# A change to a kernel

A Trainium2 kernel in Tile. Each change is traced through the code before it is run; then its result is given, and at the end why.

## The inputs

The reference program's inputs, by name, type and shape:

~~~text
x: float32 [16, 128, 512]
ctx_1024: float32 [16, 2048, 512]
L0_xattn_wq: float32 [512, 512]
L0_xattn_bq: float32 [512]
L0_xattn_wk: float32 [512, 512]
L0_xattn_bk: float32 [512]
L0_xattn_wv: float32 [512, 512]
L0_xattn_bv: float32 [512]
L0_xattn_wo: float32 [512, 512]
L0_xattn_bo: float32 [512]
L0_attn_in_proj_w: float32 [2048, 512]
L0_attn_conv_w: float32 [1024, 4]
L0_attn_conv_b: float32 [1024]
L0_attn_x_proj_w: float32 [64, 1024]
L0_attn_dt_proj_w: float32 [1024, 32]
L0_attn_dt_proj_b: float32 [1024]
L0_attn_A_log: float32 [1024, 16]
L0_attn_D: float32 [1024]
L0_attn_out_proj_w: float32 [512, 1024]
L0_attn_mlp_w1: float32 [2048, 512]
L0_attn_mlp_b1: float32 [2048]
L0_attn_mlp_w2: float32 [512, 2048]
L0_attn_mlp_b2: float32 [512]
L0_attn_norm1_w: float32 [512]
L0_ffn_cond: float32 [4, 2048, 256]
L0_ffn_mask: float32 [4, 2048]
L0_ffn_W_shared: float32 [512, 512]
L0_ffn_W_expert: float32 [512, 512]
L0_ffn_W_gate: float32 [512, 7]
L0_ffn_bias: float32 [512]
~~~

## The kernel

This version passes the check below. Parts that the changes do not touch are left out, as marked.

~~~python
from contextlib import ExitStack
import concourse.bass as bass
import concourse.tile as tile
from concourse import mybir
from concourse._compat import with_exitstack
from concourse.masks import make_identity
FP = mybir.dt.float32
AF = mybir.ActivationFunctionType
ALU = mybir.AluOpType
AX = mybir.AxisListType
PSUM = bass.MemoryType.PSUM
DRAM = bass.MemoryType.DRAM
P = 128
B, NQ, D, S = 16, 128, 512, 2048
H, HD = 16, 32
KC = D // P
SB = S // 512
DI, DS, DTR = 1024, 16, 32
EC = DI // P
DFF = 2048
FC = DFF // P
GB = 2
GT = GB * NQ
MB = 4
MT = MB * NQ
NE = 7
NH = 4
@with_exitstack
# ... lines 29 to 35 stand in the diff
    def const_in(name, shape):
        t = const.tile(shape, FP, tag=name, name=name)
        nc.gpsimd.dma_start(t, a[name])
        return t
    def row_in(pool, name):
        t = pool.tile([P, D], FP, tag=name, name=name)
        nc.gpsimd.dma_start(t, a[name].partition_broadcast(P))
        return t
    eps5 = const.tile([P, 1], FP, tag="eps5", name="eps5")
# ... lines 45 to 52 stand in the diff
    def moments(pool, dst, src):
        st = pool.tile([P, 6], FP, tag="st", name="st", bufs=4)
        nc.vector.bn_stats(st, src)
        nc.vector.bn_aggr(dst, st)
    def inv_sqrt(dst, src, eps):
        nc.scalar.activation(dst, src, AF.Sqrt, bias=eps)
        nc.vector.reciprocal(dst, dst)
    def mean_square(pool, dst, m):
# ... lines 61 to 145 stand in the diff
                        heads(ps)[:, oc, :],
                        wq[:, kc, oc * P : (oc + 1) * P],
                        xnT[:, kc, :],
                        start=(kc == 0),
                        stop=(kc == KC - 1),
                    )
            qT = pool.tile([P, KC, P], FP, tag="qT", name=f"qT{b}")
            for oc in range(KC):
                nc.scalar.activation(
                    qT[:, oc, :],
                    heads(ps)[:, oc, :],
                    AF.Identity,
                    bias=bq[:, oc : oc + 1],
# ... lines 159 to 535 stand in the diff
        ps_o = es.enter_context(tc.tile_pool(name="ps_o3", bufs=4, space=PSUM))
        ps_g = es.enter_context(tc.tile_pool(name="ps_g", bufs=1, space=PSUM))
        def fcon_in(name, shape):
            t = fcon.tile(shape, FP, tag=name, name=name)
            nc.gpsimd.dma_start(t, a[name])
            return t
        normw = row_in(fcon, "normw")
        b1 = fcon_in("b1", [P, FC])
        w2 = fcon_in("w2", [P, FC, D])
        b2 = row_in(fcon, "b2")
        wsh = fcon_in("wsh", [P, KC, D])
        wex = fcon_in("wex", [P, KC, D])
        wg = fcon_in("wg", [P, KC, NE])
        fbias = row_in(fcon, "fbias")
        ms = fcon.tile([P, B], FP, tag="ms", name="ms")
        mean_square(fcon, ms, mvz)
        inv_sqrt(rstd, ms, eps6)
        def hidden(m):
            zT = pool.tile([P, KC, MT], FP, tag="mT", name="mT", bufs=1)
            for i in range(MB):
                b = m * MB + i
                nc.vector.scalar_tensor_tensor(
                    xr[b], xr[b], rstd[:, b : b + 1], normw, ALU.mult, ALU.mult
                )
                ps = ps_w.tile([P, KC, P], FP, tag="ps", name="ps_mt")
                for kc in range(KC):
                    nc.tensor.transpose(ps[:, kc, :], xr[b][:, kc * P : (kc + 1) * P], ident)
                nc.vector.tensor_copy(zT[:, :, i * NQ : (i + 1) * NQ], ps)
            hs = []
            for fc in range(FC):
                ps = ps_w.tile([P, MT], FP, tag="ps", name="ps_h")
                for kc in range(KC):
                    nc.tensor.matmul(
                        ps,
                        w1[fc // 4][:, kc, (fc % 4) * P : (fc % 4 + 1) * P],
                        zT[:, kc, :],
# ... lines 572 to 574 left out
                t = pool.tile([P, MT], FP, tag="hs", name=f"hs{m}_{fc}", bufs=18)
                nc.scalar.activation(t, ps, AF.Gelu, bias=b1[:, fc : fc + 1])
                hs.append(t)
            return hs
        def second(m, hs):
            x1 = pool.tile([P, MB, D], FP, tag="x1", name="x1", bufs=1)
            nc.sync.dma_start(
                x1, x1d[m * MB : (m + 1) * MB].rearrange("b q d -> q b d")
            )
            mv2 = pool.tile([P, MB, 2], FP, tag="mv2", name="mv2")
            for i in range(MB):
                b = m * MB + i
                ps = ps_o.tile([P, D], FP, tag="o", name="ps_mlp")
                for fc in range(FC):
                    nc.tensor.matmul(
                        ps,
                        hs[fc][:, i * NQ : (i + 1) * NQ],
# ... lines 592 to 595 left out
                nc.gpsimd.tensor_tensor(xr[b], xr[b], b2, ALU.add)
                nc.vector.tensor_tensor(xr[b], xr[b], ps, ALU.add)
                moments(pool, mv2[:, i, :], xr[b])
            r2 = pool.tile([P, MB], FP, tag="r2", name="r2")
            mean_square(pool, r2, mv2)
            inv_sqrt(r2, r2, eps6)
            for i in range(MB):
                b = m * MB + i
                nc.vector.scalar_tensor_tensor(
                    xr[b], xr[b], r2[:, i : i + 1], normw, ALU.mult, ALU.mult
                )
                nc.vector.tensor_tensor(xr[b], xr[b], x1[:, i, :], ALU.add)
                moments(pool, mv2[:, i, :], xr[b])
            r3 = pool.tile([P, MB], FP, tag="r3", name="r3")
            inv_sqrt(r3, mv2[:, :, 1], eps5)
            return mv2, r3
        def experts(m, mv2, r3):
            pg = ps_g.tile([P, MB, NE], FP, tag="g", name="ps_g")
            fT = pool.tile([P, KC, MT], FP, tag="mT", name="fT", bufs=1)
            for i in range(MB):
                b = m * MB + i
                xf = pool.tile([P, D], FP, tag="xf", name="xf")
                nc.vector.tensor_scalar(
                    xf, xr[b], mv2[:, i, 0:1], r3[:, i : i + 1], ALU.subtract, ALU.mult
                )
                ps = ps_w.tile([P, KC, P], FP, tag="ps", name="ps_ft")
                for kc in range(KC):
                    nc.tensor.transpose(ps[:, kc, :], xf[:, kc * P : (kc + 1) * P], ident)
                nc.vector.tensor_copy(fT[:, :, i * NQ : (i + 1) * NQ], ps)
                for kc in range(KC):
                    nc.tensor.matmul(
                        pg[:, i, :],
                        fT[:, kc, i * NQ : (i + 1) * NQ],
# ... lines 629 to 633 left out
            nc.vector.tensor_reduce(gm, pg, AX.X, ALU.max)
            sc = pool.tile([P, MB, 8], FP, tag="sc", name="sc")
            nc.vector.memset(sc, 0.0)
            nc.vector.tensor_tensor(
                sc[:, :, 0:NE], pg, gm.to_broadcast([P, MB, NE]), ALU.subtract
            )
            nc.scalar.activation(sc[:, :, 0:NE], sc[:, :, 0:NE], AF.Exp)
            gs = pool.tile([P, MB, 1], FP, tag="gs", name="gs")
            nc.vector.tensor_reduce(gs, sc[:, :, 0:NE], AX.X, ALU.add)
            nc.vector.reciprocal(gs, gs)
            nc.vector.tensor_tensor(
                sc[:, :, 0:NE], sc[:, :, 0:NE], gs.to_broadcast([P, MB, NE]), ALU.mult
# ... lines 646 to 649 left out
            nc.vector.tensor_tensor(gs, top[:, :, 0:1], top[:, :, 1:2], ALU.add)
            nc.vector.reciprocal(gs, gs)
            nc.vector.tensor_tensor(
                top[:, :, 0:2], top[:, :, 0:2], gs.to_broadcast([P, MB, 2]), ALU.mult
            )
            nc.vector.tensor_tensor(gs, top[:, :, 0:1], top[:, :, 1:2], ALU.add)
            for i in range(MB):
                b = m * MB + i
                cols = slice(i * NQ, (i + 1) * NQ)
                pe = ps_o.tile([P, D], FP, tag="o", name="ps_e")
                psh = ps_o.tile([P, D], FP, tag="o", name="ps_sh")
                for ps, w in ((pe, wex), (psh, wsh)):
                    for kc in range(KC):
                        nc.tensor.matmul(
                            ps, fT[:, kc, cols], w[:, kc, :], start=(kc == 0), stop=(kc == KC - 1)
                        )
                r = pool.tile([P, D], FP, tag="res", name="res")
                nc.gpsimd.tensor_tensor(xr[b], xr[b], fbias, ALU.add)
                nc.vector.scalar_tensor_tensor(r, pe, gs[:, i, :], xr[b], ALU.mult, ALU.add)
                nc.vector.tensor_tensor(r, r, psh, ALU.add)
                nc.sync.dma_start(out[b], r)
        hs = hidden(0)
        for m in range(B // MB):
            norms = second(m, hs)
            if m + 1 < B // MB:
                hs = hidden(m + 1)
            experts(m, *norms)
def _layout(x, ctx_1024, **w):
    import numpy as np
    def rows(m):
        return m.reshape(-1, P, m.shape[1]).transpose(1, 0, 2)
    def chan(v):
        return v.reshape(-1, P).T
    def quarters(m):
        return np.stack([rows(m[:, i * 512 : (i + 1) * 512]) for i in range(4)])
    xa = {k[len("L0_xattn_") :]: v for k, v in w.items() if k.startswith("L0_xattn_")}
    sm = {k[len("L0_attn_") :]: v for k, v in w.items() if k.startswith("L0_attn_")}
# ... lines 687 to 732 left out
~~~

## The check

Each version is built for the chip and then run in the instruction-level simulator with its race detector on. The run must end, and the outputs must be finite and agree with the reference within bounds. A version can fail by a data race, a semaphore race, a deadlock, NaN or inf, wrong values, a read of memory that it has not written, or a refusal by the build. The simulator fills memory that was never written with NaN and refuses most reads of bytes that still belong to an earlier tile. Tile gives a tile its slot at its first write; tiles of one tag take their slots in the order in which the code first writes them, while other ready work may be reordered; a deadlock over slots is found when the kernel is built.

## Change 1, to the kernel above

~~~diff
--- before.py
+++ after.py
@@ -29,7 +29,6 @@
 def perceiver_layer(ctx: ExitStack, tc: tile.TileContext, a: dict, out: bass.AP):
     nc = tc.nc
     const = ctx.enter_context(tc.tile_pool(name="const", bufs=1))
-    wpool = ctx.enter_context(tc.tile_pool(name="wpool", bufs=4))
     dram = ctx.enter_context(tc.tile_pool(name="dram", bufs=1, space=DRAM))
     ident = const.tile([P, P], FP, tag="ident", name="ident")
     make_identity(nc, ident)
@@ -45,8 +44,9 @@
     nc.gpsimd.memset(eps5, 1e-5)
     eps6 = const.tile([P, 1], FP, tag="eps6", name="eps6")
     nc.gpsimd.memset(eps6, 1e-6)
-    xr = [const.tile([P, D], FP, tag=f"xr{b}", name=f"xr{b}") for b in range(B)]
     x1d = dram.tile([B, NQ, D], FP, tag="x1d", name="x1d")
+    zd = dram.tile([B, NQ, D], FP, tag="zd", name="zd")
+    bcd = dram.tile([B // GB, 2 * DS, GT], FP, tag="bcd", name="bcd")
     mv = const.tile([P, B, 2], FP, tag="mv", name="mv")
     rstd = const.tile([P, B], FP, tag="rstd", name="rstd")
     mvz = const.tile([P, B, 2], FP, tag="mvz", name="mvz")
@@ -61,85 +61,171 @@
         n = m.shape[1]
         nc.vector.tensor_tensor(dst, m[:, :, 0], m[:, :, 0], ALU.mult)
         nc.vector.tensor_tensor(dst, dst, m[:, :, 1], ALU.add)
-    def weights(name):
-        ts = []
-        for i in range(4):
-            t = wpool.tile([P, KC, 512], FP, tag="w8", name=f"{name}{i}")
-            nc.sync.dma_start(t, a[name][i])
-            ts.append(t)
-        return ts
+    def inv_sqrt_in_place(pool, dst, src, eps):
+        v = pool.tile([P, 1], FP, tag="rv", name="rv")
+        y = pool.tile([P, 1], FP, tag="ry", name="ry")
+        t = pool.tile([P, 1], FP, tag="rt", name="rt")
+        nc.vector.tensor_scalar_add(v, src, eps)
+        nc.scalar.activation(y, v, AF.Ln)
+        nc.scalar.activation(y, y, AF.Exp, scale=-0.5)
+        nc.vector.scalar_tensor_tensor(t, y, v, y, ALU.mult, ALU.mult)
+        nc.vector.tensor_scalar(t, t, -0.5, 1.5, ALU.mult, ALU.add)
+        nc.vector.tensor_tensor(dst, y, t, ALU.mult)
+    NG = B // GB
+    NU = B * SB * 4
+    LAG = 22
     with ExitStack() as es:
+        acon = es.enter_context(tc.tile_pool(name="acon", bufs=1))
         pool = es.enter_context(tc.tile_pool(name="att", bufs=2))
-        ps_s = es.enter_context(tc.tile_pool(name="ps_s", bufs=1, space=PSUM))
-        ps_w = es.enter_context(tc.tile_pool(name="ps_w", bufs=3, space=PSUM))
-        ps_a = es.enter_context(tc.tile_pool(name="ps_a", bufs=1, space=PSUM))
-        acon = es.enter_context(tc.tile_pool(name="acon", bufs=1))
+        ssm = es.enter_context(tc.tile_pool(name="ssm", bufs=2))
+        psum = es.enter_context(tc.tile_pool(name="psum", bufs=1, space=PSUM))
         es.enter_context(tc.manual_schedule())
-        bq = acon.tile([P, KC], FP, tag="bq", name="bq")
-        nc.gpsimd.dma_start(bq, a["bq"])
-        bk = acon.tile([P, KC], FP, tag="bk", name="bk")
-        nc.gpsimd.dma_start(bk, a["bk"])
-        bv = acon.tile([P, KC], FP, tag="bv", name="bv")
-        nc.gpsimd.dma_start(bv, a["bv"].rearrange("(c p) -> p c", p=P))
+        def acon_in(name, shape, src=None):
+            t = acon.tile(shape, FP, tag=name, name=name)
+            nc.gpsimd.dma_start(t, a[name] if src is None else src)
+            return t
+        banks = psum.tile([P, 4, 512], FP, tag="s", name="banks")
+        avp = psum.tile([P, 4, P], FP, tag="av", name="avp")
+        hst = psum.tile([P, NH, GT], FP, tag="h", name="hst")
+        kvp = psum.tile([P, 512], FP, tag="kv", name="kvp")
+        wk = acon.tile([P, KC, 512], FP, tag="wk", name="wk")
+        wv = acon.tile([P, KC, 512], FP, tag="wv", name="wv")
+        bq = acon_in("bq", [P, KC])
+        bk = acon_in("bk", [P, KC])
+        bv = acon_in("bv", [P, KC], a["bv"].rearrange("(c p) -> p c", p=P))
         bo = row_in(acon, "bo")
         scale = float(HD) ** -0.5
         nc.vector.tensor_scalar_mul(bq, bq, scale)
-        NU = B * SB * 4
+        ctx_t, kts, vts, qts, prs, pts, avs, stats, xts, wq_t, wo_t = ({} for _ in range(11))
+        def heads(ps):
+            return ps.rearrange("p (k q) -> p k q", q=P)
+        def load_ctx(g):
+            t = pool.tile([P, KC, 512], FP, tag="ctx", name=f"ctx{g}")
+            nc.sync.dma_start(t, a["ctxT"][g // SB, g % SB])
+            ctx_t[g] = t
+        def load_w(i, b):
+            t = pool.tile([P, KC, 512], FP, tag="wqo", name=f"wqo{i}_{b}", bufs=1)
+            nc.sync.dma_start(t, a["wqkvo"][i])
+            return t
+        def load_x(b):
+            t = pool.tile([P, D], FP, tag="x", name=f"x{b}", bufs=6)
+            nc.sync.dma_start(t, a["x"][b])
+            xts[b] = t
         def split(u):
             return u // 16, u // 4 % 4, u % 4
-        ctx_t, kts, vts, qts, pss, prs, pts, avp, avs, stats = ({} for _ in range(10))
-        def load_ctx(g):
-            t = pool.tile([P, KC, 512], FP, tag="ctx", name=f"ctx{g}", bufs=3)
-            nc.sync.dma_start(t, a["ctxT"][g // SB, g % SB])
-            ctx_t[g] = t
-        def ps_tile(name):
-            return ps_w.tile([P, 512], FP, tag="ps", name=name)
-        def heads(ps):
-            return ps.rearrange("p (k q) -> p k q", q=P)
         def k_mm(u):
-            ps = ps_tile("ps_k")
             hg = u % 4
             for kc in range(KC):
                 nc.tensor.matmul(
-                    ps,
+                    kvp,
                     wk[:, kc, hg * P : (hg + 1) * P],
                     ctx_t[u // 4][:, kc, :],
                     start=(kc == 0),
                     stop=(kc == KC - 1),
                 )
-            return ps
-        def k_out(u, ps):
+        def k_out(u):
             hg = u % 4
-            t = pool.tile([P, 512], FP, tag="kt", name=f"kt{u}", bufs=3)
-            nc.scalar.activation(t, ps, AF.Identity, bias=bk[:, hg : hg + 1])
+            t = pool.tile([P, 512], FP, tag="kt", name=f"kt{u}")
+            nc.vector.tensor_scalar(t, kvp, bk[:, hg : hg + 1], None, ALU.add)
             kts[u] = t
-        def v_mm(g, c):
-            ps = ps_tile("ps_v")
-            for kc in range(KC):
+        def v_mm(u):
+            hg = u % 4
+            for c in range(4):
+                for kc in range(KC):
+                    nc.tensor.matmul(
+                        kvp[:, c * P : (c + 1) * P],
+                        ctx_t[u // 4][:, kc, c * P : (c + 1) * P],
+                        wv[:, kc, hg * P : (hg + 1) * P],
+                        start=(kc == 0),
+                        stop=(kc == KC - 1),
+                    )
+        def v_out(u):
+            t = pool.tile([P, 512], FP, tag="v", name=f"v{u}", bufs=3)
+            nc.scalar.copy(t, kvp)
+            vts[u] = t
+        def scores(u):
+            b, sb, hg = split(u)
+            for j in range(4):
+                rows = slice(j * HD, (j + 1) * HD)
                 nc.tensor.matmul(
-                    ps,
-                    ctx_t[g][:, kc, c * P : (c + 1) * P],
-                    wv[:, kc, :],
-                    start=(kc == 0),
-                    stop=(kc == KC - 1),
-                )
-            return ps
-        def v_out(g, c, ps):
-            t = pool.tile([P, D], FP, tag="v", name=f"v{g}_{c}", bufs=9)
-            nc.vector.tensor_copy(t, ps)
-            vts[g, c] = t
-        def queries(b):
+                    banks[:, j, :], qts[b][rows, hg, :], kts[u][rows, :], start=True, stop=True
+                )
+            del kts[u]
+        def maxima(u):
+            b, sb, hg = split(u)
+            for j in (0, 2):
+                nc.vector.tensor_reduce(
+                    stats[b][0][:, sb, hg * 4 + j : hg * 4 + j + 2],
+                    banks[:, j : j + 2, :],
+                    AX.X,
+                    ALU.max,
+                    negate=True,
+                )
+        def exps(u):
+            b, sb, hg = split(u)
+            nm, sm = stats[b]
+            pr = pool.tile([P, 4, 512], FP, tag="pr", name=f"pr{u}", bufs=1)
+            for j in range(4):
+                h = hg * 4 + j
+                nc.scalar.activation(
+                    pr[:, j, :],
+                    banks[:, j, :],
+                    AF.Exp,
+                    bias=nm[:, sb, h : h + 1],
+                    accum_out=sm[:, sb, h : h + 1],
+                )
+            prs[u] = pr
+        def turn(u, i):
+            ps = heads(banks[:, i, :])
+            for j in range(4):
+                nc.tensor.transpose(ps[:, j, :], prs[u][:, j, i * P : (i + 1) * P], ident)
+            pT = pool.tile([P, 4, P], FP, tag="pT", name="pT", bufs=4)
+            if i % 2 == 0:
+                nc.vector.tensor_copy(pT, ps)
+            else:
+                nc.scalar.copy(pT, ps)
+            pts[u, i] = pT
+        def weighted(u):
+            b, sb, hg = split(u)
+            for i in range(4):
+                for j in range(4):
+                    nc.tensor.matmul(
+                        avp[j * HD : (j + 1) * HD, hg, :],
+                        vts[u][:, i * P + j * HD : i * P + (j + 1) * HD],
+                        pts[u, i][:, j, :],
+                        start=(i == 0),
+                        stop=(i == 3),
+                    )
+            for i in range(4):
+                del pts[u, i]
+            del vts[u], prs[u]
+            if hg == 3:
+                t = pool.tile([P, 4, P], FP, tag="avs", name=f"avs{b}_{sb}", bufs=5)
+                nc.scalar.copy(t, avp)
+                avs[b, sb] = t
+        def normal(b):
+            x = xts[b]
+            moments(pool, mv[:, b, :], x)
+            inv_sqrt_in_place(pool, rstd[:, b : b + 1], mv[:, b, 1:2], 1e-5)
             xn = pool.tile([P, D], FP, tag="xn", name="xn", bufs=1)
             nc.vector.tensor_scalar(
-                xn, xr[b], mv[:, b, 0:1], rstd[:, b : b + 1], ALU.subtract, ALU.mult
-            )
-            nc.gpsimd.tensor_tensor(xr[b], xr[b], bo, ALU.add)
-            ps = ps_tile("ps_xt")
+                xn, x, mv[:, b, 0:1], rstd[:, b : b + 1], ALU.subtract, ALU.mult
+            )
+            nc.gpsimd.tensor_tensor(x, x, bo, ALU.add)
+            xts[b, "n"] = xn
+            nm = pool.tile([P, SB, H], FP, tag="nm", name=f"nm{b}")
+            sm = pool.tile([P, SB, H], FP, tag="sm", name=f"sm{b}")
+            stats[b] = nm, sm
+        def turned(b, ps):
+            xn = xts.pop((b, "n"))
             for kc in range(KC):
                 nc.tensor.transpose(heads(ps)[:, kc, :], xn[:, kc * P : (kc + 1) * P], ident)
             xnT = pool.tile([P, KC, P], FP, tag="xnT", name="xnT", bufs=1)
             nc.vector.tensor_copy(xnT, heads(ps))
-            ps = ps_tile("ps_q")
+            xts[b, "t"] = xnT
+        def queries(b, ps):
+            xnT = xts.pop((b, "t"))
+            wq = wq_t.pop(b)
             for oc in range(KC):
                 for kc in range(KC):
                     nc.tensor.matmul(
@@ -159,377 +245,323 @@
                     scale=scale,
                 )
             qts[b] = qT
-            nm = pool.tile([P, SB, H], FP, tag="nm", name=f"nm{b}")
-            sm = pool.tile([P, SB, H], FP, tag="sm", name=f"sm{b}")
-            stats[b] = nm, sm
-        def scores(u):
-            b, sb, hg = split(u)
-            ps = ps_s.tile([P, 4, 512], FP, tag="s", name="ps_scores")
-            for j in range(4):
-                rows = slice(j * HD, (j + 1) * HD)
-                nc.tensor.matmul(
-                    ps[:, j, :], qts[b][rows, hg, :], kts[u][rows, :], start=True, stop=True
-                )
-            del kts[u]
-            pss[u] = ps
-        def maxima(u):
-            b, sb, hg = split(u)
-            nc.vector.tensor_reduce(
-                stats[b][0][:, sb, hg * 4 : (hg + 1) * 4], pss[u], AX.X, ALU.max, negate=True
-            )
-        def exps(u):
-            b, sb, hg = split(u)
+        def joined(b):
             nm, sm = stats[b]
-            pr = pool.tile([P, 4, 512], FP, tag="pr", name=f"pr{u}")
-            for j in range(4):
-                h = hg * 4 + j
-                nc.scalar.activation(
-                    pr[:, j, :],
-                    pss[u][:, j, :],
-                    AF.Exp,
-                    bias=nm[:, sb, h : h + 1],
-                    accum_out=sm[:, sb, h : h + 1],
-                )
-            prs[u] = pr
-            del pss[u]
-        def turn(u, i):
-            ps = ps_tile("ps_pt")
-            for j in range(4):
-                nc.tensor.transpose(
-                    heads(ps)[:, j, :], prs[u][:, j, i * P : (i + 1) * P], ident
-                )
-            pT = pool.tile([P, 4, P], FP, tag="pT", name="pT", bufs=8)
-            if i % 2 == 0:
-                nc.scalar.copy(pT, heads(ps))
-            else:
-                nc.vector.tensor_copy(pT, heads(ps))
-            pts[u, i] = pT
-        def weighted(u):
-            b, sb, hg = split(u)
-            if hg == 0:
-                avp[u // 4] = ps_a.tile([P, 4, P], FP, tag="av", name="av")
-            av = avp[u // 4]
-            for i in range(4):
-                for j in range(4):
-                    cols = slice(hg * P + j * HD, hg * P + (j + 1) * HD)
-                    nc.tensor.matmul(
-                        av[j * HD : (j + 1) * HD, hg, :],
-                        vts[u // 4, i][:, cols],
-                        pts[u, i][:, j, :],
-                        start=(i == 0),
-                        stop=(i == 3),
-                    )
-            for i in range(4):
-                del pts[u, i]
-            if hg == 3:
-                t = pool.tile([P, 4, P], FP, tag="avs", name=f"avs{b}_{sb}", bufs=6)
-                nc.scalar.copy(t, av)
-                avs[b, sb] = t
-        def joined(b):
-            nm, sm = stats.pop(b)
             lo = pool.tile([P, 1, H], FP, tag="lo", name="lo")
-            nc.vector.tensor_reduce(
-                lo.rearrange("p a h -> p (a h)"), nm.rearrange("p s h -> p h s"), AX.X, ALU.min
-            )
+            flat = lo.rearrange("p a h -> p (a h)")
+            nc.vector.tensor_reduce(flat, nm.rearrange("p s h -> p h s"), AX.X, ALU.min)
             nc.vector.tensor_tensor(nm, lo.to_broadcast([P, SB, H]), nm, ALU.subtract)
             nc.scalar.activation(nm, nm, AF.Exp)
             nc.vector.tensor_tensor(sm, sm, nm, ALU.mult)
-            nc.vector.tensor_reduce(
-                lo.rearrange("p a h -> p (a h)"), sm.rearrange("p s h -> p h s"), AX.X, ALU.add
-            )
+            nc.vector.tensor_reduce(flat, sm.rearrange("p s h -> p h s"), AX.X, ALU.add)
             nc.vector.reciprocal(lo, lo)
             nc.vector.tensor_tensor(nm, nm, lo.to_broadcast([P, SB, H]), ALU.mult)
-            fx = pool.tile([P, SB * H, HD], FP, tag="fx", name="fx", bufs=1)
-            nc.gpsimd.tensor_copy(
-                fx, nm.rearrange("p s h -> p (s h)").unsqueeze(2).to_broadcast([P, SB * H, HD])
-            )
-            return fx.rearrange("p h d -> p (h d)")
-        def factors(fx, sb):
-            ps = ps_tile("ps_f")
+        fxs = {}
+        def spread_out(b, sb):
+            fx = pool.tile([P, H, HD], FP, tag="fx", name="fx")
+            nc.gpsimd.tensor_copy(fx, stats[b][0][:, sb, :].unsqueeze(2).to_broadcast([P, H, HD]))
+            fxs[b, sb] = fx.rearrange("p h d -> p (h d)")
+        def scaled(b, sb, ps):
+            fx = fxs.pop((b, sb))
             for hg in range(4):
-                k = sb * 4 + hg
-                nc.tensor.transpose(heads(ps)[:, hg, :], fx[:, k * P : (k + 1) * P], ident)
-            return ps
-        def scaled(b, sb, ps, aT):
+                nc.tensor.transpose(heads(ps)[:, hg, :], fx[:, hg * P : (hg + 1) * P], ident)
             t = avs.pop((b, sb))
             if sb == 0:
+                aT = pool.tile([P, KC, P], FP, tag="aT", name="aT", bufs=1)
+                avs[b] = aT
                 nc.vector.tensor_tensor(aT, t, heads(ps), ALU.mult)
             else:
                 nc.vector.tensor_tensor(t, t, heads(ps), ALU.mult)
-                nc.gpsimd.tensor_tensor(aT, aT, t, ALU.add)
-        def attended(b, aT):
-            ps = ps_tile("ps_o")
+                nc.gpsimd.tensor_tensor(avs[b], avs[b], t, ALU.add)
+        def attended(b, ps):
+            aT, wo, x = avs.pop(b), wo_t.pop(b), xts[b]
             for kc in range(KC):
                 nc.tensor.matmul(
                     ps, aT[:, kc, :], wo[:, kc, :], start=(kc == 0), stop=(kc == KC - 1)
                 )
-            nc.vector.tensor_tensor(xr[b], xr[b], ps, ALU.add)
-            nc.sync.dma_start(x1d[b], xr[b])
-            moments(pool, mv[:, b, :], xr[b])
-        nc.sync.dma_start(xr[0], a["x"][0])
-        ws = []
-        for i in range(4):
-            ws.append(wpool.tile([P, KC, 512], FP, tag="w8", name=f"wqkvo{i}"))
-        wq, wk, wv, wo = ws
+            nc.vector.tensor_tensor(x, x, ps, ALU.add)
+            nc.sync.dma_start(x1d[b], x)
+            moments(pool, mv[:, b, :], x)
+            inv_sqrt_in_place(pool, rstd[:, b : b + 1], mv[:, b, 1:2], 1e-5)
+        xproj = acon_in("xproj", [P, EC, DTR + 2 * DS])
+        dtproj = acon_in("dtproj", [DTR, DI])
+        convw = acon_in("convw", [P, EC, 4])
+        convb = acon_in("convb", [P, EC])
+        dtb = acon_in("dtb", [P, EC])
+        dskip = acon_in("dskip", [P, EC])
+        aneg = acon_in("alog", [P, EC, DS])
+        zTs, xas, zss, xds, bcs, dts, wts, ysum, ys, wts_in = ({} for _ in range(10))
+        def bt(t):
+            return t.rearrange("p (b t) -> p b t", b=GB)
+        def load_win(g, i):
+            t = ssm.tile([P, KC, P], FP, tag="ws", name=f"win{g}_{i}", bufs=4)
+            nc.sync.dma_start(t, a["win"][i // 4][:, :, (i % 4) * P : (i % 4 + 1) * P])
+            wts_in[g, i] = t
+        def load_wout(g, i, ec):
+            t = ssm.tile([P, KC, P], FP, tag="ws", name=f"wout{g}_{i}_{ec}", bufs=4)
+            nc.sync.dma_start(t.rearrange("p a b -> p (a b)"), a["wout"][:, ec, :])
+            wts_in[g, i, ec] = t.rearrange("p a b -> p (a b)")
+        def normed(b):
+            x = xts[b]
+            nc.vector.tensor_scalar(
+                x, x, mv[:, b, 0:1], rstd[:, b : b + 1], ALU.subtract, ALU.mult
+            )
+        def z_turned(b, ps):
+            g, i = divmod(b, GB)
+            if i == 0:
+                zTs[g] = ssm.tile([P, KC, GT], FP, tag="zT", name=f"zT{g}", bufs=1)
+            for kc in range(KC):
+                nc.tensor.transpose(heads(ps)[:, kc, :], xts[b][:, kc * P : (kc + 1) * P], ident)
+            nc.scalar.copy(zTs[g][:, :, i * NQ : (i + 1) * NQ], heads(ps))
+        def in_proj(g, i, ps):
+            w = wts_in.pop((g, i))
+            for kc in range(KC):
+                nc.tensor.matmul(
+                    ps, w[:, kc, :], zTs[g][:, kc, :], start=(kc == 0), stop=(kc == KC - 1)
+                )
+        def x_part(g, ec, ps):
+            ps = ps[:, 0:GT]
+            in_proj(g, ec, ps)
+            t = ssm.tile([P, GT], FP, tag="xa", name=f"xa{g}_{ec}", bufs=10)
+            nc.scalar.activation(
+                t, ps, AF.Identity, bias=convb[:, ec : ec + 1], scale=convw[:, ec, 3:4]
+            )
+            for k in (2, 1, 0):
+                s = 3 - k
+                nc.vector.scalar_tensor_tensor(
+                    bt(t)[:, :, s:],
+                    bt(ps)[:, :, 0 : NQ - s],
+                    convw[:, ec, k : k + 1],
+                    bt(t)[:, :, s:],
+                    ALU.mult,
+                    ALU.add,
+                )
+            xas[g, ec] = t
+        def z_part(g, ec, ps):
+            ps = ps[:, 0:GT]
+            in_proj(g, EC + ec, ps)
+            t = ssm.tile([P, GT], FP, tag="zs", name=f"zs{g}_{ec}", bufs=16)
+            nc.scalar.copy(t, ps)
+            zss[g, ec] = t
+        def silus(g, ts):
+            for ec in range(EC):
+                nc.scalar.activation(ts[g, ec], ts[g, ec], AF.Silu)
+            nc.scalar.preload_act_table_set("natural_log_exp_and_others")
+        def x_proj(g, ps):
+            ps = ps[0 : DTR + 2 * DS, 0:GT]
+            for ec in range(EC):
+                nc.tensor.matmul(
+                    ps, xproj[:, ec, :], xas[g, ec], start=(ec == 0), stop=(ec == EC - 1)
+                )
+            xd = ssm.tile([DTR + 2 * DS, GT], FP, tag="xd", name=f"xd{g}")
+            nc.vector.tensor_copy(xd, ps)
+            nc.sync.dma_start(bcd[g], xd[DTR:, :])
+            xds[g] = xd
+        def load_bc(g, q):
+            for base in (0, DS):
+                t = ssm.tile([P, NH, GT], FP, tag="bc", name=f"bc{g}_{q}_{base}", bufs=8)
+                rows = bcd[g, base + q * NH : base + (q + 1) * NH, :]
+                nc.sync.dma_start(
+                    t.rearrange("p n t -> p (n t)"),
+                    rows.rearrange("n t -> (n t)").partition_broadcast(P),
+                )
+                bcs[g, q, base > 0] = t
+        def dt_first(g, ec, ps):
+            ps = ps[:, 0:GT]
+            nc.tensor.matmul(
+                ps, dtproj[:, ec * P : (ec + 1) * P], xds[g][0:DTR, :], start=True, stop=True
+            )
+            e = ssm.tile([P, GT], FP, tag="e", name="e", bufs=1)
+            nc.scalar.activation(e, ps, AF.Abs, bias=dtb[:, ec : ec + 1])
+            nc.scalar.activation(e, e, AF.Exp, scale=-1.0)
+            dt = ssm.tile([P, GT], FP, tag="dt", name="dt")
+            nc.vector.tensor_scalar(dt, ps, dtb[:, ec : ec + 1], 0.0, ALU.add, ALU.max)
+            u = ssm.tile([P, GT], FP, tag="u", name="u", bufs=1)
+            nc.gpsimd.tensor_scalar(u, e, 1.0, 1.0, ALU.mult, ALU.add)
+            dts[g, ec] = dt, e, u
+        def dt_second(g, ec):
+            dt, e, u = dts[g, ec]
+            nc.vector.scalar_tensor_tensor(e, u, 1.0, e, ALU.subtract, ALU.subtract)
+            nc.scalar.activation(u, u, AF.Ln)
+            nc.gpsimd.tensor_tensor(dt, dt, e, ALU.subtract)
+            nc.gpsimd.tensor_tensor(dt, dt, u, ALU.add)
+            dx = ssm.tile([P, GT], FP, tag="dx", name="dx")
+            nc.gpsimd.tensor_tensor(dx, dt, xas[g, ec], ALU.mult)
+            dts[g, ec] = dt, dx
+        def inputs(g, r):
+            ec, q = divmod(r, 4)
+            w = ssm.tile([P, NH, GT], FP, tag="w", name="w", bufs=3)
+            dx = dts[g, ec][1]
+            nc.gpsimd.tensor_tensor(
+                w, dx.unsqueeze(1).to_broadcast([P, NH, GT]), bcs[g, q, False], ALU.mult
+            )
+            wts[g, r] = w
+        def decays(g, r):
+            ec, q = divmod(r, 4)
+            dt = dts[g, ec][0]
+            nc.vector.memset(hst.rearrange("p n (b t) -> p (n b) t", b=GB)[:, :, 0:1], 0.0)
+            for i in range(NH):
+                n = q * NH + i
+                nc.scalar.activation(
+                    bt(hst[:, i, :])[:, :, 1:], bt(dt)[:, :, 1:], AF.Exp, scale=aneg[:, ec, n : n + 1]
+                )
+            if q == 0:
+                y = ssm.tile([P, GT], FP, tag="y", name="y")
+                nc.scalar.activation(y, xas[g, ec], AF.Copy, scale=dskip[:, ec : ec + 1])
+                ys[g, ec] = y
+        def scan(g, r):
+            ec, q = divmod(r, 4)
+            w = wts.pop((g, r))
+            flat = hst.rearrange("p n t -> p (n t)")
+            nc.vector.tensor_tensor_scan(
+                flat, flat, w.rearrange("p n t -> p (n t)"), 0.0, ALU.mult, ALU.add
+            )
+            nc.vector.tensor_tensor(w, hst, bcs[g, q, True], ALU.mult)
+            if q == 0:
+                s = ssm.tile([P, 2, GT], FP, tag="ysum", name="ysum")
+                nc.gpsimd.tensor_tensor(s, w[:, 0:2, :], w[:, 2:4, :], ALU.add)
+                ysum[g, ec] = s
+            else:
+                s = ysum[g, ec]
+                nc.gpsimd.tensor_tensor(s, s, w[:, 0:2, :], ALU.add)
+                nc.gpsimd.tensor_tensor(s, s, w[:, 2:4, :], ALU.add)
+            if q == 3:
+                y = ys.pop((g, ec))
+                nc.gpsimd.tensor_tensor(y, y, s[:, 0, :], ALU.add)
+                nc.gpsimd.tensor_tensor(y, y, s[:, 1, :], ALU.add)
+                nc.gpsimd.tensor_tensor(zss[g, ec], y, zss[g, ec], ALU.mult)
+                del ysum[g, ec], xas[g, ec], dts[g, ec]
+        def projected(g, i, ps):
+            b = g * GB + i
+            x = xts.pop(b)
+            for ec in range(EC):
+                nc.tensor.matmul(
+                    ps,
+                    zss[g, ec][:, i * NQ : (i + 1) * NQ],
+                    wts_in.pop((g, i, ec)),
+                    start=(ec == 0),
+                    stop=(ec == EC - 1),
+                )
+                if ec + 4 < EC:
+                    load_wout(g, i, ec + 4)
+            nc.vector.tensor_tensor(x, x, ps, ALU.add)
+            moments(pool, mvz[:, b, :], x)
+            nc.sync.dma_start(zd[b], x)
+        early, late, loads = ({} for _ in range(3))
+        def put(where, u, f):
+            where.setdefault(u, []).append(f)
+        for b in range(B):
+            s = 16 * b
+            if b:
+                put(loads, s - 11, lambda b=b: load_x(b))
+                put(loads, s - 8, lambda b=b: wq_t.update({b: load_w(0, b)}))
+                put(early, s - 6, lambda b=b: normal(b))
+                put(late, s - 5, lambda ps, b=b: turned(b, ps))
+                put(late, s - 4, lambda ps, b=b: queries(b, ps))
+            e = s + 16
+            put(loads, e - 2, lambda b=b: wo_t.update({b: load_w(3, b)}))
+            put(early, e + 1, lambda b=b: joined(b))
+            for sb in range(SB):
+                put(early, e + 1 + sb, lambda b=b, sb=sb: spread_out(b, sb))
+                put(late, e + 2 + sb, lambda ps, b=b, sb=sb: scaled(b, sb, ps))
+            put(late, e + 6, lambda ps, b=b: attended(b, ps))
+            put(early, e + 7, lambda b=b: normed(b))
+            put(late, e + 8, lambda ps, b=b: z_turned(b, ps))
+        for g in range(NG):
+            p = 32 * (g + 1)
+            for ec in range(EC):
+                put(loads, p + 7 + ec, lambda g=g, ec=ec: load_win(g, ec))
+                put(loads, p + 7 + ec, lambda g=g, ec=ec: load_win(g, EC + ec))
+                put(late, p + 9 + ec, lambda ps, g=g, ec=ec: x_part(g, ec, ps))
+                put(late, p + 9 + ec, lambda ps, g=g, ec=ec: z_part(g, ec, ps))
+            put(early, p + 17, lambda g=g: silus(g, xas))
+            put(late, p + 18, lambda ps, g=g: x_proj(g, ps))
+            for q in range(4):
+                put(loads, p + 19 + q, lambda g=g, q=q: load_bc(g, q))
+            put(early, p + 19, lambda g=g: silus(g, zss))
+            s = p + LAG
+            for ec in range(EC):
+                put(late, s - 3 + 4 * ec, lambda ps, g=g, ec=ec: dt_first(g, ec, ps))
+                put(early, s - 2 + 4 * ec, lambda g=g, ec=ec: dt_second(g, ec))
+            for i in range(GB):
+                for ec in range(4):
+                    put(loads, s + 32 + 2 * i, lambda g=g, i=i, ec=ec: load_wout(g, i, ec))
+                put(late, s + 33 + 2 * i, lambda ps, g=g, i=i: projected(g, i, ps))
+        load_x(0)
         nc.sync.dma_start(wk, a["wqkvo"][1])
         load_ctx(0)
         nc.sync.dma_start(wv, a["wqkvo"][2])
-        nc.sync.dma_start(wq, a["wqkvo"][0])
-        load_ctx(1)
-        nc.sync.dma_start(wo, a["wqkvo"][3])
-        for b in range(1, B):
-            nc.sync.dma_start(xr[b], a["x"][b])
-        k_out(0, k_mm(0))
-        for c in range(4):
-            v_out(0, c, v_mm(0, c))
-        moments(pool, mv[:, 0, :], xr[0])
-        inv_sqrt(rstd[:, 0:1], mv[:, 0:1, 1], eps5)
-        bvx = pool.tile([P, KC, P], FP, tag="fx", name="bvx", bufs=1)
+        wo = load_w(3, -1)
+        nc.scalar.preload_act_table_set("natural_log_exp_and_others")
+        nc.scalar.activation(aneg, aneg, AF.Exp)
+        nc.vector.tensor_scalar_mul(aneg, aneg, -1.0)
+        bvx = pool.tile([P, KC, P], FP, tag="fx", name="bvx")
         nc.vector.tensor_copy(bvx, bv.unsqueeze(2).to_broadcast([P, KC, P]))
-        ps = ps_tile("ps_b")
+        k_mm(0)
+        k_out(0)
+        v_mm(0)
+        v_out(0)
+        ps = banks[:, 0, :]
         for kc in range(KC):
             nc.tensor.matmul(ps, bvx[:, kc, :], wo[:, kc, :], start=(kc == 0), stop=(kc == KC - 1))
         nc.vector.tensor_tensor(bo, bo, ps, ALU.add)
-        queries(0)
-        for b in range(1, B):
-            moments(pool, mv[:, b, :], xr[b])
-        inv_sqrt(rstd[:, 1:], mv[:, 1:, 1], eps5)
-        joint = None
-        for u in range(NU + 7):
-            at = u % 16
-            live, prev = u < NU, 1 <= u <= NU
-            if live and u % 4 == 0 and u // 4 + 2 < B * SB:
+        wq_t[0] = load_w(0, 0)
+        load_ctx(1)
+        normal(0)
+        turned(0, banks[:, 1, :])
+        queries(0, banks[:, 2, :])
+        last = 32 * NG + LAG + 32 + 4
+        for u in range(last):
+            live = u < NU
+            for f in loads.get(u, ()):
+                f()
+            if u % 4 == 3 and u // 4 + 2 < B * SB:
                 load_ctx(u // 4 + 2)
             if live:
                 scores(u)
-            if 2 <= u < NU + 2:
-                weighted(u - 2)
+            if 1 <= u <= NU:
+                weighted(u - 1)
             if live:
                 maxima(u)
-            if prev:
-                turn(u - 1, 0)
-                turn(u - 1, 1)
             if u + 1 < NU:
-                ps = k_mm(u + 1)
+                k_mm(u + 1)
+            for f in early.get(u, ()):
+                f()
             if live:
                 exps(u)
             if u + 1 < NU:
-                k_out(u + 1, ps)
-            if prev:
-                turn(u - 1, 2)
-                turn(u - 1, 3)
-            if live and u // 4 + 1 < B * SB:
-                v_out(u // 4 + 1, u % 4, v_mm(u // 4 + 1, u % 4))
-            done = u // 16 - 1
-            if done >= 0:
-                if at == 1:
-                    joint = joined(done)
-                    aT = pool.tile([P, KC, P], FP, tag="aT", name="aT", bufs=1)
-                elif at in (2, 3, 4, 5):
-                    scaled(done, at - 2, factors(joint, at - 2), aT)
-                elif at == 6:
-                    attended(done, aT)
-            if at == 12 and u // 16 + 1 < B:
-                queries(u // 16 + 1)
-    win = weights("win")
+                k_out(u + 1)
+            if live:
+                for i in range(4):
+                    turn(u, i)
+            g, r = divmod(u - 32 - LAG, 32)
+            scans = 0 <= g < NG
+            if scans:
+                decays(g, r)
+            for i, f in enumerate(late.get(u, ())):
+                f(banks[:, i % 4, :])
+            if u + 1 < NU:
+                v_mm(u + 1)
+            if scans:
+                scan(g, r)
+            g, r = divmod(u + 1 - 32 - LAG, 32)
+            if 0 <= g < NG:
+                inputs(g, r)
+            if u + 1 < NU:
+                v_out(u + 1)
     with ExitStack() as es:
-        pool = es.enter_context(tc.tile_pool(name="ssm", bufs=2))
-        mcon = es.enter_context(tc.tile_pool(name="mcon", bufs=1))
-        ps_w = es.enter_context(tc.tile_pool(name="ps_w2", bufs=3, space=PSUM))
-        ps_h = es.enter_context(tc.tile_pool(name="ps_h", bufs=2, space=PSUM))
-        ps_y = es.enter_context(tc.tile_pool(name="ps_y", bufs=1, space=PSUM))
-        def mcon_in(name, shape):
-            t = mcon.tile(shape, FP, tag=name, name=name)
-            nc.gpsimd.dma_start(t, a[name])
-            return t
-        xproj = mcon_in("xproj", [P, EC, DTR + 2 * DS])
-        dtproj = mcon_in("dtproj", [DTR, DI])
-        convw = mcon_in("convw", [P, EC, 4])
-        convb = mcon_in("convb", [P, EC])
-        dtb = mcon_in("dtb", [P, EC])
-        dskip = mcon_in("dskip", [P, EC])
-        aneg = mcon_in("alog", [P, EC, DS])
-        wout = mcon_in("wout", [P, EC, D])
-        nc.scalar.activation(aneg, aneg, AF.Exp)
-        nc.vector.tensor_scalar_mul(aneg, aneg, -1.0)
-        sel = mcon.tile([DTR + 2 * DS, 2 * DS, P], FP, tag="sel", name="sel")
-        nc.vector.tensor_copy(
-            sel,
-            ident[0 : DTR + 2 * DS, DTR : DTR + 2 * DS]
-            .unsqueeze(2)
-            .to_broadcast([DTR + 2 * DS, 2 * DS, P]),
-        )
-        inv_sqrt(rstd, mv[:, :, 1], eps5)
-        def bt(t):
-            return t.rearrange("p (b t) -> p b t", b=GB)
-        def project(g):
-            zT = pool.tile([P, KC, GT], FP, tag="zT", name="zT", bufs=1)
-            xa, zs = [], []
-            xd = pool.tile([DTR + 2 * DS, GT], FP, tag="xd", name="xd")
-            def normed(i):
-                b = g * GB + i
-                nc.vector.tensor_scalar(
-                    xr[b], xr[b], mv[:, b, 0:1], rstd[:, b : b + 1], ALU.subtract, ALU.mult
-                )
-                ps = ps_w.tile([P, KC, P], FP, tag="ps", name="ps_zt")
-                for kc in range(KC):
-                    nc.tensor.transpose(ps[:, kc, :], xr[b][:, kc * P : (kc + 1) * P], ident)
-                nc.scalar.copy(zT[:, :, i * NQ : (i + 1) * NQ], ps)
-            def in_proj(ec):
-                ps = ps_w.tile([P, GT], FP, tag="ps", name="ps_in")
-                for kc in range(KC):
-                    nc.tensor.matmul(
-                        ps,
-                        win[ec // 4][:, kc, (ec % 4) * P : (ec % 4 + 1) * P],
-                        zT[:, kc, :],
-                        start=(kc == 0),
-                        stop=(kc == KC - 1),
-                    )
-                return ps
-            def x_part(ec):
-                ps = in_proj(ec)
-                xp = pool.tile([P, GB, NQ + 3], FP, tag="xp", name="xp")
-                nc.gpsimd.memset(xp[:, :, 0:3], 0.0)
-                nc.scalar.copy(xp[:, :, 3:], bt(ps))
-                t = pool.tile([P, GT], FP, tag="xa", name=f"xa{g}_{ec}", bufs=16)
-                nc.vector.tensor_scalar(
-                    bt(t), xp[:, :, 0:NQ], convw[:, ec, 0:1], convb[:, ec : ec + 1], ALU.mult, ALU.add
-                )
-                for k in range(1, 4):
-                    nc.vector.scalar_tensor_tensor(
-                        bt(t), xp[:, :, k : k + NQ], convw[:, ec, k : k + 1], bt(t), ALU.mult, ALU.add
-                    )
-                xa.append(t)
-            def z_part(ec):
-                t = pool.tile([P, GT], FP, tag="zs", name=f"zs{g}_{ec}", bufs=16)
-                nc.scalar.copy(t, in_proj(EC + ec))
-                zs.append(t)
-            def silus():
-                for t in xa + zs:
-                    nc.scalar.activation(t, t, AF.Silu)
-                nc.scalar.preload_act_table_set("natural_log_exp_and_others")
-                ps = ps_w.tile([DTR + 2 * DS, GT], FP, tag="ps", name="ps_xp")
-                for ec in range(EC):
-                    nc.tensor.matmul(
-                        ps, xproj[:, ec, :], xa[ec], start=(ec == 0), stop=(ec == EC - 1)
-                    )
-                nc.vector.tensor_copy(xd, ps)
-            units = [lambda i=i: normed(i) for i in range(GB)]
-            units += [lambda ec=ec: x_part(ec) for ec in range(EC)]
-            units += [lambda ec=ec: z_part(ec) for ec in range(EC)]
-            units += [silus]
-            return units, xa, zs, xd
-        def spread(g, xd, q):
-            both = []
-            for base in (0, DS):
-                t = pool.tile([P, NH, GT], FP, tag="bc", name=f"bc{g}_{q}_{base}", bufs=8)
-                for i in range(0, NH, 2):
-                    ps = ps_w.tile([P, 2, GT], FP, tag="ps", name="ps_bc")
-                    for k in range(2):
-                        nc.tensor.matmul(
-                            ps[:, k, :],
-                            sel[:, base + q * NH + i + k, :],
-                            xd,
-                            start=True,
-                            stop=True,
-                        )
-                    nc.scalar.copy(t[:, i : i + 2, :], ps)
-                both.append(t)
-            return both
-        def steps(xd, xa, ec):
-            ps = ps_w.tile([P, GT], FP, tag="ps", name="ps_dt")
-            nc.tensor.matmul(
-                ps, dtproj[:, ec * P : (ec + 1) * P], xd[0:DTR, :], start=True, stop=True
-            )
-            e = pool.tile([P, GT], FP, tag="e", name="e")
-            nc.scalar.activation(e, ps, AF.Abs, bias=dtb[:, ec : ec + 1])
-            nc.scalar.activation(e, e, AF.Exp, scale=-1.0)
-            dt = pool.tile([P, GT], FP, tag="dt", name="dt")
-            nc.vector.tensor_scalar(dt, ps, dtb[:, ec : ec + 1], 0.0, ALU.add, ALU.max)
-            u = pool.tile([P, GT], FP, tag="u", name="u")
-            nc.vector.tensor_scalar_add(u, e, 1.0)
-            nc.vector.scalar_tensor_tensor(e, u, 1.0, e, ALU.subtract, ALU.subtract)
-            nc.gpsimd.tensor_tensor(dt, dt, e, ALU.subtract)
-            nc.scalar.activation(u, u, AF.Ln)
-            nc.gpsimd.tensor_tensor(dt, dt, u, ALU.add)
-            dx = pool.tile([P, GT], FP, tag="dx", name="dx")
-            nc.gpsimd.tensor_tensor(dx, dt, xa[ec], ALU.mult)
-            return dt, dx
-        def scan(dt, dx, xa, zs, bc, ec, after):
-            py = ps_y.tile([P, GT], FP, tag="y", name="ps_y")
-            for q in range(DS // NH):
-                h = ps_h.tile([P, NH, GT], FP, tag="h", name="ps_h")
-                flat = h.rearrange("p n t -> p (n t)")
-                nc.vector.memset(
-                    h.rearrange("p n (b t) -> p (n b) t", b=GB)[:, :, 0:1], 0.0
-                )
-                for i in range(NH):
-                    n = q * NH + i
-                    nc.scalar.activation(
-                        bt(h[:, i, :])[:, :, 1:], bt(dt)[:, :, 1:], AF.Exp, scale=aneg[:, ec, n : n + 1]
-                    )
-                w = pool.tile([P, NH, GT], FP, tag="w", name="w", bufs=4)
-                nc.gpsimd.tensor_tensor(
-                    w, dx.unsqueeze(1).to_broadcast([P, NH, GT]), bc[q][0], ALU.mult
-                )
-                wf = w.rearrange("p n t -> p (n t)")
-                nc.vector.tensor_tensor_scan(flat, flat, wf, 0.0, ALU.mult, ALU.add)
-                nc.vector.tensor_tensor(w, h, bc[q][1], ALU.mult)
-                for i in range(NH):
-                    n = q * NH + i
-                    nc.tensor.matmul(
-                        py, ident, w[:, i, :], start=(n == 0), stop=(n == DS - 1)
-                    )
-                after(q)
-            t = pool.tile([P, GT], FP, tag="yt", name="yt")
-            nc.vector.scalar_tensor_tensor(
-                t, xa[ec], dskip[:, ec : ec + 1], py, ALU.mult, ALU.add
-            )
-            nc.vector.tensor_tensor(zs[ec], t, zs[ec], ALU.mult)
-        def projected(g, zs, i):
-            b = g * GB + i
-            ps = ps_w.tile([P, D], FP, tag="ps", name="ps_out")
-            for ec in range(EC):
-                nc.tensor.matmul(
-                    ps,
-                    zs[ec][:, i * NQ : (i + 1) * NQ],
-                    wout[:, ec, :],
-                    start=(ec == 0),
-                    stop=(ec == EC - 1),
-                )
-            nc.vector.tensor_tensor(xr[b], xr[b], ps, ALU.add)
-            moments(pool, mvz[:, b, :], xr[b])
-        NG = B // GB
-        left = []
-        es.enter_context(tc.manual_schedule(engines={mybir.EngineType.Activation}))
-        units, xa, zs, xd = project(0)
-        for unit in units:
-            unit()
-        bc = [spread(0, xd, q) for q in range(DS // NH)]
-        cur = steps(xd, xa, 0)
-        for g in range(NG):
-            units, nxa, nzs, nxd = project(g + 1) if g + 1 < NG else ([], None, None, None)
-            units = left + units
-            nbc = []
-            for ec in range(EC):
-                n = -(-len(units) // (EC - 1))
-                for unit in units[ec * n : (ec + 1) * n]:
-                    unit()
-                if ec + 1 < EC:
-                    nxt = steps(xd, xa, ec + 1)
-                elif g + 1 < NG:
-                    nxt = steps(nxd, nxa, 0)
-                def after(q):
-                    if ec == EC - 1 and g + 1 < NG:
-                        nbc.append(spread(g + 1, nxd, q))
-                scan(*cur, xa, zs, bc, ec, after)
-                cur = nxt
-            left = [lambda g=g, zs=zs, i=i: projected(g, zs, i) for i in range(GB)]
-            xa, zs, xd, bc = nxa, nzs, nxd, nbc
-        for unit in left:
-            unit()
-    w1 = weights("w1")
-    with ExitStack() as es:
+        wpool = es.enter_context(tc.tile_pool(name="wpool", bufs=4))
+        w1 = []
+        for i in range(4):
+            t = wpool.tile([P, KC, 512], FP, tag="w8", name=f"w1{i}")
+            nc.sync.dma_start(t, a["w1"][i])
+            w1.append(t)
+        xpool = es.enter_context(tc.tile_pool(name="xpool", bufs=1))
+        xr = []
+        for b in range(B):
+            t = xpool.tile([P, D], FP, tag=f"xr{b}", name=f"xr{b}")
+            nc.sync.dma_start(t, zd[b])
+            xr.append(t)
         pool = es.enter_context(tc.tile_pool(name="ffn", bufs=2))
         fcon = es.enter_context(tc.tile_pool(name="fcon", bufs=1))
         ps_w = es.enter_context(tc.tile_pool(name="ps_w3", bufs=3, space=PSUM))
~~~

### Trace

1. The hunks, in order.
 - Setup: the outer `wpool` goes and `xr` leaves `const`. DRAM tiles `zd` and `bcd` come.
 - `inv_sqrt_in_place` is new, with tags `rv`, `ry`, `rt`.
 - Attention and the state-space phase share one `ExitStack`: SBUF pools `acon`, `att`, `ssm`, and PSUM tiles `banks`, `avp`, `hst`, `kvp` used in place.
 - Weights, context and x now stream through tags `wqo` (1 slot), `ctx` (2), `x` (6) and `ws` (4).
 - The loop runs on tables `loads`, `early`, `late`, with `LAG = 22`.
 - The last phase opens its own `wpool` and reads `xr` back from `zd`.

2. PSUM. `banks` is 4 x 512 fp32, so four banks. `avp` is one, `hst` is 4 x 256 x 4 = 4096 bytes, so two, and `kvp` is one. That is 8 of 8. The FFN pools open after this stack closes, so PSUM fits exactly.

3. Shared accumulators: does any open group lose its bits? In `v_mm`, `c` is outer and `kc` inner, so each group in `kvp` finishes before the next `start` clears the bank. In `weighted`, `i` is outer and `j` inner, so four groups are open at once. They write `avp[j * HD : (j + 1) * HD, hg, :]`, four different quadrants, and the zero region is bank times quadrant. An earlier `hg` is complete by then and its data is not cleared. No loss.

4. New arithmetic. `inv_sqrt_in_place` forms y = exp(-0.5 ln v), then y(1.5 - 0.5 v y²), a Newton step. The convolution starts with tap 3 plus bias and adds `ps[0 : NQ - s]` into `t[s:]` within each batch entry, which is causal with zero history. The operands of the new Pool instructions (`e`, `u`, `w`, `s`, `y`, `zss`) are all SBUF tiles, so the ban on Pool access to PSUM is kept.

5. Single-slot weights. `wq` of b+1 loads at 16b+8 and is used at 16b+12. `wo` of b loads at 16b+14 and is used at 16b+22. The next `wq` loads at 16b+24. The uses precede the reloads.

6. Tag `bc`, 8 slots, two per q. With p = 32(g+1), `load_bc(g, q)` is at p+19+q and the last `scan` with that q is at p+22+28+q = p+50+q. The next group's load is at p+51+q, one trip later. Tag `xa`, 10 slots: tile (g+1, ec) comes at p+41+ec and needs (g, ec-2) free, last read at p+25+4(ec-2). For ec=7 that is p+45 against p+48. Both hold.

7. Tag `ws`. At u = p+9 the loads of the third pair come in code before `x_part(g, 0)`, the reader that frees a slot. That reader needs only the first pair, already loaded, so the queue waits and then goes on.

8. Tag `x`, 6 slots. `load_x(b)` sits at 16b-11: x0 before the loop, x1..x5 at 5, 21, 37, 53, 69, and x6 at 85. When does x0 die? `projected(0, 0)` is at s+33 with s = 32+22 = 54, so 87, and it ends with `nc.sync.dma_start(zd[b], x)`. So x6 is wanted two trips before x0 is released. The first four loads of `wout` that `projected` needs are at u = 86. All three are issued from `nc.sync`, in the order load x6, `wout` loads, store of x0.

9. Does that close into a cycle? `es.enter_context(tc.manual_schedule())` names no engines, while the removed phase named Activation alone. If it holds SP to code order, load x6 waits for a store behind it in its own queue, and the build finds a deadlock. If SP may reorder ready work, the `wout` loads and the store pass ahead. This trace does not settle which. This is a strong suspicion resting on that meaning.

10. SBUF space: three pools plus `const` are now open at once. `const`: `ident` 512, two epsilons 8, `mv` and `mvz` 256, `rstd` 64, in all 840 bytes per partition.

11. `acon`: `wk` and `wv` 16384, three biases 48, `bo` 2048, `xproj` 2048, `dtproj` 4096 (32 partitions, but reserved on all), `convw` 128, three [P, EC] tiles 96, `aneg` 512. Sum 25360.

12. `att`: `ctx` 16384, `wqo` 8192, `x` 12288, `kt` 4096, `v` 6144, `pr` 8192, `pT` 8192, `avs` 10240, `xn` 2048, `xnT` 2048, `nm` and `sm` 1024, `qT` 4096, `fx` 4096, `aT` 2048: 89088. `st` 96, the three small tags 24 and `lo` 128 make 89336.

13. `ssm`: `ws` 8192, `zT` 4096, `xa` 10240, `zs` 16384, `xd` 2048, `bc` 32768, `e` and `u` 2048, `dt` and `dx` 4096, `w` 12288, `y` 2048, `ysum` 4096. Sum 98304.

14. Total: 840 + 25360 + 89336 + 98304 = 213840 bytes. The Trainium skill's SBUF page gives 224 KiB active less 16 KiB of DMA descriptor scratch, 212992 bytes, marked as approximate. The total is 848 bytes over. Padding of small tiles only adds. The removed state-space phase came to about 206 thousand bytes by the same method, under the limit, so no printed line shows that more is available.

15. Remaining places. `zd` and `bcd` are DRAM tiles, written before they are read, so Tile orders the read-backs. The last phase holds `wpool` 32768, `xr` 32768 and the unchanged FFN pools, well under the limit.

16. Weighing. Two faults stand, both in the build. The space overrun holds on every schedule, by 848 bytes, if the stated size is exact. The x-slot cycle needs SP held in code order. Pools must have addresses before a slot cycle at u = 85 can matter, so the refusal for space should be met first, with deadlock the close second. The forecast is a build refusal for lack of SBUF space.

Verdict before the run: the build refuses it (chance of passing: 12 in 100).

### Result

The version was refused by the build.

~~~text
ValueError: Not enough space for pool "ssm" with 96 kb per partition, max_allocated=0 in MemoryType.SB. There was 94.71875 kb per partition left
  Pool allocated at kernel.py:80
  line 762, in kernel: perceiver_layer(tc, args, out)
~~~

## Trying a fix

Step 14 found the overrun: pool "ssm" asks 96 kb, 94.71875 kb are left, so 1312 bytes are missing. Only Pool touches `ysum`, so one slot suffices and frees 2048. Steps 8 and 9's cycle goes too: `load_x` moves behind the store of x0.

~~~diff
--- before.py
+++ after.py
@@ -419,5 +419,5 @@
             nc.vector.tensor_tensor(w, hst, bcs[g, q, True], ALU.mult)
             if q == 0:
-                s = ssm.tile([P, 2, GT], FP, tag="ysum", name="ysum")
+                s = ssm.tile([P, 2, GT], FP, tag="ysum", name="ysum", bufs=1)
                 nc.gpsimd.tensor_tensor(s, w[:, 0:2, :], w[:, 2:4, :], ALU.add)
                 ysum[g, ec] = s
@@ -454,5 +454,5 @@
             s = 16 * b
             if b:
-                put(loads, s - 11, lambda b=b: load_x(b))
+                put(loads, s - 8, lambda b=b: load_x(b))
                 put(loads, s - 8, lambda b=b: wq_t.update({b: load_w(0, b)}))
                 put(early, s - 6, lambda b=b: normal(b))
~~~

`ssm` falls to 94 kb, 0.71875 kb under what is left. The last reads of one `ysum` precede the next first write on the same engine. x6 now loads at u = 88, after `projected(0, 0)` at 87 and before `normal(6)` at 90; later x tiles keep that distance. What remains is a fault that the refusal hid, such as a cycle over the `ws` slots or a rejected operand in the long merged loop. Chance of passing: 77 in 100.

The patched version passed the check.

The run confirms that both hunks together pass; the patched version was not run on a chip. The `ysum` hunk cures the overrun and gives up only a slot that Pool's order hardly used; `w` with `bufs=2` would free 4096. No run tested the `ysum` hunk alone, so no run shows that the cycle was there before; the `load_x` hunk gives up three trips of prefetch. "later x tiles keep that distance" is false: x7 loads at 104, its slot's store comes at 89.

## Why change 1 failed

All pools open together must fit in the space of one partition. The message gives what `ssm` asked and what the pools opened before it had left, and tile shapes times `bufs` give the size asked. Before the change the attention and state-space pools stood in separate `ExitStack` blocks, so the first set was closed when the second opened. The single `ysum` slot makes the next first write wait for the last read.

On a chip. The build refuses this version, so no program exists and nothing reaches a chip.

The trace in hindsight. Steps 10 to 14 decided it. Step 14's "848 bytes over" is false: the message gives 1312, since 464 bytes fewer were left than the trace's sums and the approximate limit allow. Step 6's "last read at p+25+4(ec-2)" is false: `xas` is last read by the Copy at `q == 0`, p+22+4(ec-2), so p+42 for ec=7; its closure stands.

The second fault, in steps 8 and 9, was never run alone, and step 9 rested on a guess about `manual_schedule()`. The patched version does not have it: x6 loads at 88, after `projected(0, 0)` at 87 has issued the store that frees the slot.

To carry over. When a change merges two phases so that their pools are open together, add up bytes per partition for every open pool, bufs included, with small tiles rounded up, and treat a total within a few hundred bytes of an approximate limit as undecided until the build reports the space left. The patched version passed with 0.71875 kb to spare.
